# A change to a kernel

A Trainium2 kernel in raw Bass. Each change is traced through the code before it is run; then its result is given, and at the end why.

## The inputs

From the reference program:

~~~python
kernel_name = 'mk_decoder_postln_d2_seqx_r8_027c34'
~~~

The reference program's inputs, by name, type and shape:

~~~text
x: float32 [64, 64, 256]
ctx_2048: float32 [64, 64, 256]
mask_BxSx4224_bf0: bool [64, 64, 528]
mask_BxSxS2_ff0: float32 [64, 64, 64]
L0_attn_Wq: float32 [256, 256]
L0_attn_bq: float32 [256]
L0_attn_Wk: float32 [256, 256]
L0_attn_bk: float32 [256]
L0_attn_Wv: float32 [256, 256]
L0_attn_bv: float32 [256]
L0_attn_Wo: float32 [256, 256]
L0_attn_bo: float32 [256]
L0_attn_slopes: float32 [16]
L0_xattn_wq: float32 [256, 256]
L0_xattn_wk: float32 [256, 256]
L0_xattn_wv: float32 [256, 256]
L0_xattn_wo: float32 [256, 256]
L0_ffn_W1: float32 [1024, 256]
L0_ffn_B1: float32 [1024]
L0_ffn_W2: float32 [256, 1024]
L0_ffn_B2: float32 [256]
L1_attn_W_q: float32 [256, 256]
L1_attn_W_kv: float32 [256, 256]
L1_attn_W_o: float32 [256, 256]
L1_xattn_wq: float32 [256, 256]
L1_xattn_bq: float32 [256]
L1_xattn_wk: float32 [256, 256]
L1_xattn_bk: float32 [256]
L1_xattn_wv: float32 [256, 256]
L1_xattn_bv: float32 [256]
L1_xattn_wo: float32 [256, 256]
L1_xattn_bo: float32 [256]
L1_ffn_Wr: float32 [256, 8]
L1_ffn_Wg: float32 [8, 256, 176]
L1_ffn_Wu: float32 [8, 256, 176]
L1_ffn_Wd: float32 [8, 176, 256]
L1_ffn_Sg: float32 [256, 704]
L1_ffn_Su: float32 [256, 704]
L1_ffn_Sd: float32 [704, 256]
L1_ffn_Wsg: float32 [256, 1]
~~~

## The kernel

This version passes the check below. Parts that the changes do not touch are left out, as marked.

~~~python
from contextlib import ExitStack
import numpy as np
import concourse.bass as bass
# ... lines 4 to 9 stand in the diff
XY = mybir.AxisListType.XY
ABSMAX = bass.bass_isa.ReduceOp.absmax
BATCH, SEQ, D = 64, 64, 256
P = 128
NT = BATCH * SEQ // P
KC = D // P
H, HD = 16, 16
HQ = 4
F1 = 1024
E8, FE, FS = 8, 176, 704
NU = E8 + FS // FE
FH = NU * FE
NH = -(-FH // P)
QMAX = 127.0
# ... lines 24 to 30 stand in the diff
    return not isinstance(count, int) or count > 0
def apart(k, eng, *counts):
    for count in counts:
        if not isinstance(count, int):
            eng.compute_val(count)
    eng.wait_ge(k.filled, 2)
# ... lines 37 to 45 left out
def landed(u, parity, n):
    return 8 * n * (u - parity) + 16 * n
def live(t, s):
    return not isinstance(t, int) or 0 <= t - s < NT
def stage_rows(k, sp, t, p, staged, x_turned):
    if past(t - 1):
        sp.wait_ge(x_turned, t - 1)
    sp.dma_start(k.xs[:, p, :], k.x[:, t, :]).then_inc(staged[p], 16)
def declare(nc, ctx, io):
    def sb(name, shape, dt=F32):
        return ctx.enter_context(nc.sbuf_tensor(name, shape, dt))
    k = Named()
    k.nc, k.io, k.sb = nc, io, sb
    k.sem = lambda name: ctx.enter_context(nc.semaphore(name))
    k.ps = ctx.enter_context(nc.psum_tensor("ps", [P, 8, 512], F32))
    k.x = sb("x_res", [P, NT, D])
# ... lines 62 to 68 stand in the diff
    k.mask2 = sb("mask2", [P, 2])
    k.half = sb("minus_half", [P, 32])
    k.xs = sb("x_rows", [P, 2, D])
    k.xt1 = sb("x_turned", [P, KC, P])
    k.xtq = sb("x_turned_q", [P, KC, P], BF16)
    k.sc = sb("scores", [P, 2, H, SEQ])
    k.wide = k.sc[:].rearrange("p b h j -> p b (h j)")
    k.mx, k.ri = sb("row_max", [P, 2, H]), sb("row_inv", [P, H])
# ... lines 77 to 79 left out
    k.on, k.ot = sb("o_rows", [P, D]), sb("o_t", [P, KC, P])
    k.xt = sb("x_t", [P, 2, KC, 2, 2, SEQ])
# ... lines 82 to 87 left out
    k.ln_sum, k.ln_stats, k.ln_mv, k.ln_eps, k.ln_rstd, k.x_ready = (
        k.sem("ln_" + n) for n in ("sum", "stats", "mv", "eps", "rstd", "x_ready"))
    return k
def norm_stats(k, dve, ph, u, p):
    dve.wait_ge(k.ln_sum, ph * NT + u + 1)
# ... lines 93 to 96 left out
def norm_rstd(k, pool, ph, u, p):
    apart(k, pool, ph * NT + u + 1)
    pool.wait_ge(k.ln_mv, ph * NT + u + 1)
    pool.tensor_scalar(k.rstd[:, p, :], k.mv[:, p, 1:2], EPS, None, ALU.add).then_inc(k.ln_eps, 1)
    pool.wait_ge(k.ln_eps, ph * NT + u + 1)
    pool.tensor_tensor(k.rstd[:, p, :], k.rstd[:, p, :], k.half[:, 0:1], ALU.pow).then_inc(k.ln_rstd, 1)
def norm_apply(k, dve, ph, u, p, out):
    dve.wait_ge(k.ln_rstd, ph * NT + u + 1)
    dve.tensor_scalar(out, k.r[:, p, :], k.mv[:, p, 0:1], k.rstd[:, p, :], ALU.subtract,
# ... lines 106 to 123 stand in the diff
    k.w2q = sb("w2q", [P, F1 // P, D], BF16)
    k.b1, k.b2 = w("b1", [P, F1]), w("b2", [P, D])
    w1f = k.shared[:, 0:2048].rearrange("p (c n) -> p c n", c=KC)
    w2f = k.shared[:, 2048:4096].rearrange("p (c n) -> p c n", c=F1 // P)
    k.gmax, k.wscale = sb("gmax", [P, 2]), sb("wscale", [P, 2])
    amax, wrq = sb("amax", [P, 6]), sb("wrq", [P, 6])
    k.f_in, k.f_out = sb("f_in", [P, KC, 2 * D]), sb("f_out", [P, 3, D])
    k.tri = w("tri", [P, P])
    fnat = {n: k.shared[:, 4096 + 512 * i:4608 + 512 * i].rearrange("p (c n) -> p c n", c=KC)
            for i, n in enumerate(("f_wq", "f_wkv", "f_wo", "dft"))}
    idft = k.shared[:, 6144:6912].rearrange("p (c n) -> p c n", c=KC)
    k.c1 = {n: w("c1_" + n, [P, KC, D]) for n in ("wk", "wv")}
# ... lines 136 to 139 left out
    cnat = [k.shared[:, 6912:7424].rearrange("p (c n) -> p c n", c=KC),
            k.shared[:, 7424:7936].rearrange("p (c n) -> p c n", c=KC)]
    wsr = sb("wsr", [P, 4])
# ... lines 143 to 189 stand in the diff
        e.wait_ge(s_ws, 1)
        e.reciprocal(wrq[:, 2:6], wsr[:]).then_inc(s_ws, 1)
        e.wait_ge(s_ws, 2)
        for j in range(4):
            e.tensor_scalar(cnat[j // 2][:, j % 2, :], cnat[j // 2][:, j % 2, :], wrq[:, 2 + j:3 + j], ROUND,
                            ALU.mult, ALU.add).then_inc(s_q, 1)
            e.tensor_scalar(diag[:, j, :], k.ident[:], wsr[:, j:j + 1], None, ALU.mult).then_inc(s_q, 1)
        e.wait_ge(s_gm, 1)
        e.reciprocal(wrq[:, 0:2], k.gmax[:]).then_inc(s_ws, 1)
        done(e.tensor_scalar(k.wscale[:], k.gmax[:], 1.0 / (QMAX * QMAX), None, ALU.mult))
        e.wait_ge(s_ws, 3)
        e.tensor_scalar(wrq[:, 0:2], wrq[:, 0:2], QMAX, None, ALU.mult).then_inc(s_ws, 1)
        e.wait_ge(s_ws, 4)
        e.tensor_scalar(w1f, w1f, wrq[:, 0:1], ROUND, ALU.mult, ALU.add).then_inc(s_q, 1)
        e.tensor_scalar(w2f, w2f, wrq[:, 1:2], ROUND, ALU.mult, ALU.add).then_inc(s_q, 1)
# ... lines 205 to 207 left out
        for j in range(2):
            e.wait_ge(s_tr, j + 1)
            done(e.tensor_scalar((k.c1_wqq, k.c1_woq)[j][:].rearrange("p c (o n) -> p c o n", o=KC),
                                 k.ps[:, j, :].rearrange("p (o c n) -> p c o n", o=KC, c=KC),
                                 ROUND, None, ALU.subtract))
        e.wait_ge(s_mm, 1)
        done(e.tensor_scalar(k.c1_sq[:], k.ps[:, 2, 0:D], 0.25, None, ALU.mult))
# ... lines 215 to 217 left out
            done(e.tensor_copy(k.f_in[:, :, D * i:D * i + D], k.ps[:, 3 + i, :].rearrange("p (c n) -> p c n", c=KC)))
        done(e.tensor_copy(k.f_out[:, 0:2, :], k.ps[:, 5, :].rearrange("p (c n) -> p c n", c=2)))
# ... lines 220 to 228 stand in the diff
            for o in range(KC):
                for c in range(KC):
                    m = e.transpose(k.ps[:, j, (o * KC + c) * P:(o * KC + c + 1) * P],
                                    cnat[j][:, o, c * P:(c + 1) * P], k.ident[:])
# ... lines 233 to 243 left out
                m = e.matmul(k.ps[:, 5 + c // 2, c % 2 * D:(c % 2 + 1) * D], idft[:, f, c * P:(c + 1) * P],
                             fnat["f_wo"][:, f, :], start=(f == 0), stop=(f == KC - 1))
# ... lines 246 to 254 stand in the diff
    name = f"h{ph}_"
    if not cross:
        k.heads = Named()
        (k.heads.kproj, k.heads.vproj, k.heads.q_out, k.heads.k_out, k.heads.v_out, k.heads.scored,
# ... lines 259 to 261 left out
            k.sem("h_" + n) for n in ("kproj", "vproj", "q_out", "k_out", "v_out", "scored", "biased", "maxed",
# ... lines 263 to 266 left out
    if cross:
        cs = Named()
        (cs.o_out, cs.v_bias, cs.o_max, cs.o_scale, cs.o_inv, cs.y_scaled) = (
            k.sem("hc_" + n) for n in ("o_out", "v_bias", "o_max", "o_scale", "o_inv", "y_scaled"))
    loaded = [k.sem(name + "loaded_even"), k.sem(name + "loaded_odd")]
    S, PT, QK, V, O, Y = ps[:, 0:2, :], ps[:, 2:4, :], ps[:, 4, :], ps[:, 5, :], ps[:, 6, 0:272], ps[:, 7, :]
    O = O.rearrange("p (g n) -> p g n", g=8)
    OT, YY = Y[:, 0:D], Y[:, D:2 * D]
    wk, wv = (k.c1["wk"], k.c1["wv"]) if cross else (k.a0["wk"], k.a0["wv"])
    bk = k.c1_bk if cross else k.a0_bk
    n_in = 3 if cross else 1
    def sync(e):
        def step(t, p):
            if live(t, 0):
                if past(t - 1):
                    e.wait_ge(s.vproj, base + t - 1)
                if cross:
                    if past(t - 1):
                        e.wait_ge(s.scored, base + t - 1)
                    if past(t - 1):
                        e.wait_ge(s.biased, base + t - 1)
                e.dma_start(k.xt[:, p], io["ctx_t" if cross else "x_t"][t]).then_inc(loaded[p], 16)
                if cross:
                    e.wait_ge(k.q_ready, NT)
                    e.dma_start(k.qt[:, p], k.q_all[:, t]).then_inc(loaded[p], 16)
                    e.dma_start(k.msk[:, p], io["mask"][t]).then_inc(loaded[p], 16)
        over_tiles(e, 4, step)
    def tensor(e):
        def step(t, p):
            q = 1 - p
            if live(t, 1):
# ... lines 298 to 303 left out
                for rg in range(2):
                    for c in range(KC):
                        for bt in range(2):
                            rows = slice(64 * rg, 64 * rg + 64)
# ... lines 308 to 409 left out
    def vector(e):
        def step(t, p):
# ... lines 412 to 439 left out
            if live(t, 3):
# ... lines 441 to 445 left out
                else:
                    e.tensor_tensor(k.r[:, q, :], YY, k.x[:, t - 3, :], ALU.add).then_inc(k.ln_sum, 1)
            if live(t, 2):
# ... lines 449 to 452 left out
                e.tensor_tensor(k.on[:].rearrange("p (g h d) -> p g h d", g=8, h=2),
                                O[:, :, 0:32].rearrange("p g (h d) -> p g h d", h=2), inv, ALU.mult).then_inc(s.o_norm, 1)
            if live(t, 3) and cross:
                e.wait_ge(cs.y_scaled, t - 2)
                e.tensor_tensor(k.r[:, q, :], k.r[:, q, :], k.x[:, t - 3, :], ALU.add).then_inc(k.ln_sum, 1)
            if live(t, 2) and cross:
                e.wait_ge(s.o_norm, base + t - 1)
                e.tensor_tensor(k.on[:], k.on[:], k.c1_bv[:], ALU.add).then_inc(cs.v_bias, 1)
                e.wait_ge(cs.v_bias, t - 1)
                e.tensor_reduce(k.om[:, p, 0:1], k.on[:], X, ALU.max, apply_absolute_value=True).then_inc(cs.o_max, 1)
# ... lines 463 to 469 left out
            if live(t, 2) and cross:
                e.wait_ge(cs.o_inv, t - 1)
                e.tensor_scalar(k.on[:], k.on[:], k.om[:, p, 2:3], ROUND, ALU.mult, ALU.add).then_inc(cs.o_out, 1)
        over_tiles(e, 4, step)
    def gpsimd(e):
        def step(t, p):
            q = 1 - p
            if live(t, 1):
                e.wait_ge(s.maxed, base + t)
                e.tensor_tensor(k.sc[:, q], k.sc[:, q], k.mx[:, q].unsqueeze(2).broadcast_to([P, H, SEQ]),
                                ALU.subtract).then_inc(s.shifted, 1)
            if live(t, 3):
                norm_rstd(k, e, ph, t - 3, q)
# ... lines 483 to 488 stand in the diff
    return {"sync": sync, "gpsimd": gpsimd, "vector": vector, "tensor": tensor, "scalar": scalar}
def quantised_queries(k, ph):
# ... lines 491 to 493 left out
    (s.maxed, s.scaled, s.inverted, s.rounded, s.turned, s.xt_out, s.projected, s.dequant, s.q_rows, s.q_turned) = (
        k.sem("qq_" + n) for n in ("maxed", "scaled", "inverted", "rounded", "turned", "xt_out", "projected",
        "dequant", "q_rows", "q_turned"))
    k.q_ready = k.sem("q_ready")
    XT, Q, QT = ps[:, 0, 0:D], ps[:, 1, 0:D], ps[:, 2, 0:D]
    def vector(e):
        if past(b):
            e.wait_ge(k.x_ready, b)
        def step(t, p):
            q = 1 - p
            if live(t, 0):
                if past(t - 1):
                    e.wait_ge(s.rounded, t - 1)
                e.tensor_reduce(k.om[:, p, 0:1], k.x[:, t, :], X, ALU.max, apply_absolute_value=True).then_inc(s.maxed, 1)
                e.wait_ge(s.maxed, t + 1)
                if past(t - 1):
                    e.wait_ge(s.dequant, t - 1)
                e.tensor_scalar(k.om[:, p, 1:2], k.om[:, p, 0:1], 1.0 / QMAX, QEPS, ALU.mult,
                                ALU.max).then_inc(s.scaled, 1)
                e.wait_ge(s.scaled, t + 1)
                e.reciprocal(k.om[:, p, 2:3], k.om[:, p, 1:2]).then_inc(s.inverted, 1)
                e.wait_ge(s.inverted, t + 1)
                if past(t - 1):
                    e.wait_ge(s.turned, t - 1)
                e.tensor_scalar(k.xs[:, p, :], k.x[:, t, :], k.om[:, p, 2:3], ROUND, ALU.mult,
                                ALU.add).then_inc(s.rounded, 1)
            if live(t, 1):
                e.wait_ge(s.projected, t)
                if past(t - 2):
                    e.wait_ge(s.q_turned, t - 2)
                e.scalar_tensor_tensor(out=k.r[:, q, :], in0=Q, scalar=k.om[:, q, 1:2], in1=k.c1_sq[:],
                                       op0=ALU.mult, op1=ALU.mult).then_inc(s.dequant, 1)
                e.wait_ge(s.dequant, t)
                e.tensor_tensor(k.r[:, q, :], k.r[:, q, :], k.c1_bq[:], ALU.add).then_inc(s.q_rows, 1)
        over_tiles(e, 2, step)
# ... lines 529 to 566 left out
def wide_attention(k, ph):
    nc, io, sb, ps = k.nc, k.io, k.sb, k.ps
# ... lines 569 to 575 left out
    s.ctx = [k.sem("wa_ctx_even"), k.sem("wa_ctx_odd")]
# ... lines 577 to 581 left out
    XT, V, S, PT, O, Y = (ps[:, 0, 0:D], ps[:, 2, :], ps[:, 3, 0:P], ps[:, 4, 0:P], ps[:, 5, 0:D],
                          ps[:, 6, 0:D])
    QK = (ps[:, 1, 0:D], ps[:, 7, 0:D])
    W, SCALE = k.c0, D ** -0.5
    def sync(e):
        if past(b):
            e.wait_ge(k.x_ready, b)
        def step(t, p):
            q = 1 - p
            if live(t, 0):
                stage_rows(k, e, t, p, s.staged, s.x_turned)
            if live(t, 1):
                if past(t - 2):
                    e.wait_ge(s.scored, t - 2)
                for c in range(KC):
                    e.dma_start(kk[:, q, c, :, 0, :], io["ctx_t"][t - 1, :, c, :, 0, :]).then_inc(s.ctx[q], 16)
                if past(t - 2):
                    e.wait_ge(s.weighed, t - 2)
                e.dma_start(vv[0:SEQ, q], io["ctx"][t - 1]).then_inc(s.ctx_v[q], 16)
        over_tiles(e, 4, step)
# ... lines 602 to 701 left out
    def vector(e):
        def step(t, p):
            q = 1 - p
            if live(t, 2):
                e.wait_ge(s.scored, t - 1)
                e.tensor_reduce(st[:, p, 0:1], S, X, ALU.max).then_inc(s.maxed, 1)
                e.wait_ge(s.maxed, t - 1)
                e.tensor_scalar(st[:, p, 1:2], st[:, p, 0:1], -SCALE, None, ALU.mult).then_inc(s.negated, 1)
            if live(t, 4):
                norm_apply(k, e, ph, t - 4, p, k.x[:, t - 4, :])
            if live(t, 3):
                e.wait_ge(s.exped, t - 2)
                e.reciprocal(st[:, q, 3:4], st[:, q, 2:3]).then_inc(s.inverted, 1)
            if live(t, 1):
                e.wait_ge(s.qk, t)
                if past(t - 2):
                    e.wait_ge(s.scored, t - 2)
                for c in range(KC):
                    m = e.tensor_copy(kk[:, q, c, :, 1, :], QK[1][:, c * P:(c + 1) * P].rearrange(
                        "p (b j) -> p b j", b=2))
                m.then_inc(s.k_out, 1)
            if live(t, 3):
                e.wait_ge(s.weighed, t - 2)
                if past(t - 3):
                    e.wait_ge(s.y_done, t - 3)
                e.tensor_copy(k.ot[:], O.rearrange("p (c n) -> p c n", c=KC)).then_inc(s.o_out, 1)
                e.wait_ge(s.y_done, t - 2)
                e.wait_ge(s.inverted, t - 2)
                e.scalar_tensor_tensor(out=k.r[:, q, :], in0=Y, scalar=st[:, q, 3:4], in1=k.x[:, t - 3, :],
                                       op0=ALU.mult, op1=ALU.add).then_inc(k.ln_sum, 1)
                norm_stats(k, e, ph, t - 3, q)
        over_tiles(e, 4, step)
    return {"sync": sync, "gpsimd": gpsimd, "vector": vector, "tensor": tensor, "scalar": scalar}
def quantised_ffn(k, ph):
# ... lines 736 to 739 left out
        s.gelu, s.h_max, s.h_inv, s.h_scale, s.h_out_scale, s.h_rounded, s.h_turned, s.ht_a, s.y_done) = (
# ... lines 741 to 743 left out
    ht = k.shared[:, 3968:4480].bitcast(BF16).rearrange("p (c n) -> p c n", c=F1 // P)
    fs = k.sb("ffn_scales", [P, 2, 8])
    XT, HB, HT, Y = ps[:, 0, 0:D], ps[:, 1:3, :], ps[:, 3:5, :], ps[:, 5, 0:D]
# ... lines 747 to 806 left out
    def tensor(e):
        def step(t, p):
# ... lines 809 to 833 left out
            if live(t, 0):
                e.wait_ge(s.rounded, t + 1)
                if past(t):
                    e.wait_ge(s.xt_out, t)
                for c in range(KC):
                    m = e.transpose(XT[:, c * P:(c + 1) * P], k.xs[:, p, c * P:(c + 1) * P], k.ident[:])
                m.then_inc(s.x_turned, 1)
        over_tiles(e, 4, step)
        e.wait_ge(k.x_ready, b + NT)
    def scalar(e):
        def step(t, p):
# ... lines 845 to 848 left out
            if live(t, 2):
                e.wait_ge(s.h_turned, t - 1)
# ... lines 851 to 854 left out
            if live(t, 0):
                e.wait_ge(s.x_turned, t + 1)
                if past(t):
                    e.wait_ge(s.hidden, t)
                nc.scalar.activation(k.xtq[:], XT.rearrange("p (c n) -> p c n", c=KC), ACT.Copy,
                                     bias=-ROUND).then_inc(s.xt_out, 1)
        over_tiles(e, 4, step)
    return {"gpsimd": gpsimd, "vector": vector, "tensor": tensor, "scalar": scalar}
def fourier_attention(k, ph):
# ... lines 864 to 866 left out
    (s.x_turned, s.xt_out, s.projected, s.squared, s.norm2, s.root, s.inv, s.normed, s.q_turned, s.qt_out,
        s.cumulated, s.p_main, s.p_cross, s.p_sum, s.y_done) = (
        k.sem("fa_" + n) for n in ("x_turned", "xt_out", "projected", "squared", "norm2", "root", "inv",
        "normed", "q_turned", "qt_out", "cumulated", "p_main", "p_cross", "p_sum", "y_done"))
    n2 = k.sb("norms", [P, 2, 2 * H])
# ... lines 872 to 877 stand in the diff
    A = (ps[:, 1, :], ps[:, 5, :])
    def sync(e):
        if past(b):
            e.wait_ge(k.x_ready, b)
# ... lines 882 to 887 stand in the diff
            q = 1 - p
            if live(t, 2):
# ... lines 890 to 892 left out
                e.tensor_tensor(pr[:, p, 2, :], cr[:, 0, :], cr[:, 1, :], ALU.add).then_inc(s.p_sum, 1)
# ... lines 894 to 896 left out
    def tensor(e):
        def step(t, p):
            q = 1 - p
            if live(t, 1):
                e.wait_ge(s.xt_out, t)
# ... lines 902 to 906 left out
            if live(t, 0):
                e.wait_ge(s.staged[p], landed(t, p, 1))
                if past(t):
                    e.wait_ge(s.xt_out, t)
                for c in range(KC):
                    m = e.transpose(XT[:, c * P:(c + 1) * P], k.xs[:, p, c * P:(c + 1) * P], k.ident[:])
                m.then_inc(s.x_turned, 1)
# ... lines 914 to 928 left out
            if live(t, 3):
                e.wait_ge(s.p_main, t - 2)
                e.wait_ge(s.p_sum, t - 2)
                if past(b + t - 3):
                    e.wait_ge(k.ln_sum, b + t - 3)
                for c in range(3):
                    m = e.matmul(Y, pr[:, q, c, :], k.f_out[:, c, :], start=(c == 0), stop=(c == 2))
# ... lines 936 to 938 left out
    def scalar(e):
        def step(t, p):
            q = 1 - p
            if live(t, 1):
                e.wait_ge(s.projected, t)
# ... lines 944 to 949 stand in the diff
                    e.wait_ge(s.projected, t)
                nc.scalar.copy(k.xt1[:], XT.rearrange("p (c n) -> p c n", c=KC)).then_inc(s.xt_out, 1)
# ... lines 952 to 954 left out
            if live(t, 2):
# ... lines 956 to 960 left out
                nc.scalar.copy(k.qt[:, 0], QT.rearrange("p (c n) -> p c n", c=KC)).then_inc(s.qt_out, 1)
        over_tiles(e, 4, step)
    def vector(e):
        def step(t, p):
            q = 1 - p
            if live(t, 1):
                e.wait_ge(s.squared, t)
                e.tensor_reduce(n2[:, q].rearrange("p (s h) -> p s h", s=2),
                                sq.rearrange("p (s r h) -> p s h r", s=2, h=H), X, ALU.add).then_inc(s.norm2, 1)
            if live(t, 2):
                e.wait_ge(s.qt_out, t - 1)
                e.wait_ge(s.cumulated, t - 1)
                if past(t - 3):
                    e.wait_ge(s.y_done, t - 3)
                if past(t - 2):
                    e.wait_ge(s.p_sum, t - 2)
                e.tensor_tensor(cr[:, 0, :], k.qt[:, 0, 0, :], C[:, P:D], ALU.mult).then_inc(s.p_cross, 1)
                e.tensor_tensor(cr[:, 1, :], k.qt[:, 0, 1, :], C[:, 0:P], ALU.mult).then_inc(s.p_cross, 1)
                e.tensor_tensor(pr[:, p, 0:2, :], k.qt[:, 0], C.rearrange("p (c n) -> p c n", c=2),
                                ALU.mult).then_inc(s.p_main, 1)
            if live(t, 4):
                norm_apply(k, e, ph, t - 4, p, k.x[:, t - 4, :])
            if live(t, 1):
                e.wait_ge(s.root, t)
                e.reciprocal(n2[:, q], n2[:, q]).then_inc(s.inv, 1)
                e.wait_ge(s.inv, t)
                if past(t - 2):
                    e.wait_ge(s.cumulated, t - 2)
# ... lines 989 to 994 stand in the diff
                norm_stats(k, e, ph, t - 3, q)
        over_tiles(e, 4, step)
    return {"sync": sync, "gpsimd": gpsimd, "vector": vector, "tensor": tensor, "scalar": scalar}
def router(k, ph):
    nc, sb, ps = k.nc, k.sb, k.ps
    b = ph * NT
    s = Named()
    (s.x_turned, s.xt_out, s.logit, s.exped) = (
        k.sem("ro_" + n) for n in ("x_turned", "xt_out", "logit", "exped"))
    s.logged, s.chain, k.coef_ready = k.sem("ro_logged"), k.sem("ro_chain"), k.sem("coef_ready")
    s.staged = [k.sem("ro_staged_even"), k.sem("ro_staged_odd")]
    NE = E8 + 1
    lg = sb("logits", [P, NT, NE])
    k.coef = sb("coef", [P, NT, NE])
    w8 = [k.wide[:, i // 2, 256 * (i % 2):256 * (i % 2) + 256].rearrange("p (t e) -> p t e", e=E8) for i in range(4)]
    m1, rank = sb("router_max", [P, NT]), k.rank
    XT, L = ps[:, 0, 0:D], ps[:, 1, 0:NE]
    xt = (k.xt1, k.ot)
    def sync(e):
        if past(b):
            e.wait_ge(k.x_ready, b)
        def step(t, p):
            if live(t, 0):
                stage_rows(k, e, t, p, s.staged, s.x_turned)
        over_tiles(e, 1, step)
    def tensor(e):
        def step(t, p):
            q = 1 - p
            if live(t, 0):
                e.wait_ge(s.staged[p], landed(t, p, 1))
                if past(t):
                    e.wait_ge(s.xt_out, t)
                for c in range(KC):
                    m = e.transpose(XT[:, c * P:(c + 1) * P], k.xs[:, p, c * P:(c + 1) * P], k.ident[:])
                m.then_inc(s.x_turned, 1)
            if live(t, 1):
                e.wait_ge(s.xt_out, t)
# ... lines 1032 to 1038 left out
    def scalar(e):
        def step(t, p):
            if live(t, 0):
# ... lines 1042 to 1044 left out
                nc.scalar.copy(xt[p][:], XT.rearrange("p (c n) -> p c n", c=KC)).then_inc(s.xt_out, 1)
# ... lines 1046 to 1048 left out
        nc.scalar.activation(k.coef[:, :, E8], lg[:, :, E8], ACT.Exp, scale=-1.0).then_inc(s.exped, 1)
    def vector(e):
        n = [0]
        def link(ins):
            n[0] += 1
            ins.then_inc(s.chain, 1)
            e.wait_ge(s.chain, n[0])
        def step(t, p):
            if live(t, 0):
                e.wait_ge(s.logit, t + 1)
                e.tensor_copy(lg[:, t, :], L).then_inc(s.logged, 1)
        over_tiles(e, 1, step)
        e.wait_ge(s.logged, NT)
        wide = [P, NT, E8]
        m = m1[:].unsqueeze(2).broadcast_to(wide)
        by_rank = rank[:].unsqueeze(1).broadcast_to(wide)
        pr, w, one, two = w8
        link(e.tensor_reduce(m1[:], lg[:, :, 0:E8], X, ALU.max))
        link(e.tensor_tensor(pr, lg[:, :, 0:E8], m, ALU.subtract))
        e.wait_ge(s.exped, 2)
        link(e.tensor_reduce(m1[:], pr, X, ALU.add))
        link(e.reciprocal(m1[:], m1[:]))
        link(e.tensor_tensor(pr, pr, m, ALU.mult))
        link(e.tensor_scalar(k.coef[:, :, E8], k.coef[:, :, E8], 1.0, None, ALU.add))
        link(e.reciprocal(k.coef[:, :, E8], k.coef[:, :, E8]))
        link(e.tensor_copy(w, pr))
        for mark in (one, two):
            link(e.tensor_reduce(m1[:], w, X, ALU.max))
            link(e.tensor_tensor(mark, w, m, ALU.is_equal))
            link(e.tensor_tensor(mark, mark, by_rank, ALU.mult))
            link(e.tensor_reduce(m1[:], mark, X, ALU.max))
            link(e.tensor_tensor(mark, mark, m, ALU.is_equal))
# ... lines 1081 to 1095 stand in the diff
    co = k.sb("coef_tile", [P, 2, E8 + 1])
    act = k.shared[:, 6400:7104].rearrange("p (q u n) -> p q u n", q=2, u=2)
    out = k.shared[:, 7104:7616].rearrange("p (q n) -> p q n", q=2)
    XT, Y = ps[:, 0, 0:D], ps[:, 7, 0:D]
    GU = [ps[:, 1:3, :], ps[:, 3:5, :]]
    HT = [ps[:, 5, :], ps[:, 6, :]]
# ... lines 1102 to 1108 stand in the diff
                norm_rstd(k, e, ph, t - 2, p)
        over_tiles(e, 3, step)
    def tensor(e):
        def step(t, p):
            q = 1 - p
            for j in range(PAIRS):
                if live(t, 1):
                    if j == 0:
                        e.wait_ge(s.xt_out, t)
# ... lines 1118 to 1148 stand in the diff
                    m.then_inc(s.h_turned, 1)
        over_tiles(e, 3, step)
    def scalar(e):
        def step(t, p):
            for j in range(PAIRS):
                if live(t, 1):
# ... lines 1155 to 1172 stand in the diff
        def step(t, p):
            q = 1 - p
            for j in range(PAIRS):
                if live(t, 1):
                    e.wait_ge(s.silu, PAIRS * (t - 1) + j + 1)
                    if j == 0:
                        e.wait_ge(s.coef_in[q], landed(t - 1, q, 1))
                        if past(GROUPS * (t - 2)):
                            e.wait_ge(s.h_turned, GROUPS * (t - 2))
                    for u in range(2):
                        unit = 2 * j + u
                        e.scalar_tensor_tensor(out=h[:, q, unit * FE:(unit + 1) * FE], in0=act[:, j % 2, u, :],
# ... lines 1185 to 1197 stand in the diff
        e.wait_ge(k.coef_ready, 1)
        def step(t, p):
            q = 1 - p
            if live(t, 0):
                stage_rows(k, e, t, p, s.staged, s.x_turned)
                if past(NU * (t - 1)):
                    e.wait_ge(s.hidden, NU * (t - 1))
                e.dma_start(co[:, p], k.coef[:, t, :]).then_inc(s.coef_in[p], 16)
            if live(t, 3):
                e.wait_ge(k.x_ready, b + t - 2)
                e.dma_start(io["out"][t - 3], out[:, q, :]).then_inc(s.stored[q], 16)
        over_tiles(e, 3, step)
# ... lines 1210 to 1220 stand in the diff
        @block.sync
        def _(e):
            for st in stages:
# ... lines 1224 to 1226 left out
        def _(e):
            for st in stages:
# ... lines 1229 to 1248 left out
def constants():
    i = np.arange(P)
    c = {"ident": np.eye(P), "mask4": (i[:, None] // HD) % HQ == np.arange(HQ)[None],
# ... lines 1252 to 1254 left out
         "rank": np.tile(E8 - np.arange(E8), (P, 1))}
# ... lines 1256 to 1270 left out
def layouts(a):
    def wt(w):
        return w.T.reshape(-1, P, w.shape[0]).transpose(1, 0, 2)
    def nat(w):
        return w.reshape(-1, P, w.shape[1]).transpose(1, 0, 2)
    def col(v):
        return v.reshape(-1, P).T
    def row(v):
        return np.broadcast_to(v[None], (P, v.shape[0]))
    def tiles_t(x):
        x = x.reshape(NT, 2, SEQ, KC, P).transpose(0, 4, 3, 1, 2)[:, :, :, :, None]
        return np.broadcast_to(x, (NT, P, KC, 2, 2, SEQ))
    o = head_order()
    x, ctx = a["x"].reshape(-1, D), a["ctx_2048"].reshape(-1, D)
# ... lines 1285 to 1292 stand in the diff
        "mask": a["mask_BxSxS2_ff0"].reshape(NT, P, SEQ),
        "a0_wq": wt(a["L0_attn_Wq"]), "a0_wk": wt(a["L0_attn_Wk"]), "a0_wv": wt(a["L0_attn_Wv"][o]),
        "a0_wo": wt(a["L0_attn_Wo"][:, o]), "a0_bq": col(a["L0_attn_bq"]), "a0_bk": col(a["L0_attn_bk"]),
        "a0_bv": col(a["L0_attn_bv"][o]), "a0_bo": row(a["L0_attn_bo"]),
        "slopes": row(a["L0_attn_slopes"].reshape(KC, 2, HQ).transpose(1, 0, 2).reshape(-1)),
        "c0_wq": wt(a["L0_xattn_wq"]), "c0_wk": wt(a["L0_xattn_wk"]), "c0_wv": wt(a["L0_xattn_wv"]),
        "c0_wo": wt(a["L0_xattn_wo"]),
        "w1": wt(a["L0_ffn_W1"]), "w2": wt(a["L0_ffn_W2"]), "b1": row(a["L0_ffn_B1"]), "b2": row(a["L0_ffn_B2"]),
        "f_wq": nat(a["L1_attn_W_q"]), "f_wkv": nat(a["L1_attn_W_kv"]), "f_wo": wt(a["L1_attn_W_o"]),
# ... lines 1302 to 1309 stand in the diff
    return out
def kernel(**inputs):
# ... lines 1312 to 1314 left out
    arrays = layouts({n: np.asarray(v) for n, v in inputs.items()})
    io = {n: nc.dram_tensor(f"in_{n}", a.shape, mybir.dt.from_np(a.dtype), kind="ExternalInput").ap()
          for n, a in arrays.items()}
    io["out"] = nc.dram_tensor("out_0", (NT, P, D), F32, kind="ExternalOutput").ap()
# ... lines 1319 to 1321 left out
~~~

## The check

Each version is built for the chip and then run in the instruction-level simulator with its race detector on. The run must end, and the outputs must be finite and agree with the reference within bounds. A version can fail by a data race, a semaphore race, a deadlock, NaN or inf, wrong values, a read of memory that it has not written, or a refusal by the build. The simulator fills memory that was never written with NaN and refuses most reads of bytes that still belong to an earlier tile.

## Change 1, to the kernel above

~~~diff
--- before.py
+++ after.py
@@ -4,6 +4,7 @@
 from concourse import mybir
 from concourse.alu_op_type import AluOpType as ALU
 F32 = mybir.dt.float32
+F16 = mybir.dt.float16
 BF16 = mybir.dt.bfloat16
 ACT = mybir.ActivationFunctionType
 X = mybir.AxisListType.X
@@ -24,7 +25,10 @@
 QEPS = 1e-8
 EPS = 1e-5
 ROUND = 1.5 * 2.0 ** 23
-N_READY = 16
+N_FIRST, N_READY = 4, 16
+GW, EW = KC * NU * 2 * FE, KC * NU * 2 * FE + NH * D
+EC = EW // NT
+X_SCALE, W_SCALE, H_SCALE = 2.0 ** 10, 2.0 ** 10, 2.0 ** 4
 class Named:
     pass
 def past(count):
@@ -62,7 +66,7 @@
     k.shared = sb("shared", [P, 8192])
     k.q_all = k.shared[:].rearrange("p (t c n) -> p t c n", t=NT, c=KC)
     k.h_rows = k.shared[:, 0:2 * FH].rearrange("p (b n) -> p b n", b=2)
-    k.h_t = k.shared[:, 2 * FH:2 * FH + NH * P].rearrange("p (c n) -> p c n", c=NH)
+    k.h_t = k.shared[:, 2 * FH:2 * FH + NH * P].bitcast(F16).rearrange("p (s c n) -> p s c n", s=2, c=NH)
     k.ident = sb("ident", [P, P])
     k.ones = sb("ones", [P, P])
     k.mask4 = sb("mask4", [P, HQ])
@@ -106,18 +110,18 @@
                       ALU.mult).then_inc(k.x_ready, 1)
 def setup(k):
     nc, io, sb = k.nc, k.io, k.sb
-    s_ld, s_ld2, s_fill = k.sem("w_loaded"), k.sem("x_loaded"), k.sem("filled")
+    s_ld, s_rest, s_fill = k.sem("w_loaded"), k.sem("w_rest_loaded"), k.sem("filled")
+    k.x_first, k.x_rest = k.sem("x_first_loaded"), k.sem("x_rest_loaded")
     k.filled = s_fill
-    k.s_ld2 = s_ld2
-    loads = []
-    def w(name, shape):
+    first, loads = [], []
+    def w(name, shape, to=loads):
         t = sb("w_" + name, shape)
-        loads.append((t, io[name]))
+        to.append((t, io[name]))
         return t
-    k.a0 = {n: w("a0_" + n, [P, KC, D]) for n in ("wq", "wk", "wv", "wo")}
-    k.a0_bq, k.a0_bk, k.a0_bv = (w("a0_" + n, [P, KC]) for n in ("bq", "bk", "bv"))
-    k.a0_bo = w("a0_bo", [P, D])
-    slopes, dist = w("slopes", [P, H]), w("dist", [P, SEQ])
+    k.a0 = {n: w("a0_" + n, [P, KC, D], first) for n in ("wq", "wk", "wv", "wo")}
+    k.a0_bq, k.a0_bk, k.a0_bv = (w("a0_" + n, [P, KC], first) for n in ("bq", "bk", "bv"))
+    k.a0_bo = w("a0_bo", [P, D], first)
+    slopes, dist = w("slopes", [P, H], first), w("dist", [P, SEQ], first)
     k.alibi = sb("alibi", [P, H, SEQ])
     k.c0 = {n: w("c0_" + n, [P, KC, D]) for n in ("wq", "wk", "wv", "wo")}
     k.w1q = sb("w1q", [P, KC, F1], BF16)
@@ -143,47 +147,58 @@
     diag = sb("diag", [P, 4, P])
     k.rank = w("rank", [P, E8])
     k.wr = w("wr", [P, KC, E8 + 1])
-    k.gu = w("gu", [P, KC, NU, 2 * FE])
-    k.dn = sb("w_dn", [P, NH, D])
+    k.w_hi, k.w_lo = sb("w_hi", [P, EW], F16), sb("w_lo", [P, EW], F16)
     loads += [(w1f, io["w1"]), (w2f, io["w2"]), (idft, io["idft"]),
               (cnat[0], io["c1_wq"]), (cnat[1], io["c1_wo"])]
     loads += [(fnat[n], io[n]) for n in fnat]
-    loads += [(k.ident, io["ident"]), (k.mask4, io["mask4"]), (k.mask2, io["mask2"])]
-    loads += [(k.dn[:, 0:NH - 1, :], io["dn"]), (k.dn[0:FH - (NH - 1) * P, NH - 1, :], io["dn_tail"])]
+    first += [(k.ident, io["ident"]), (k.mask4, io["mask4"]), (k.mask2, io["mask2"])]
     s_am, s_gm, s_ws, s_q, s_tr, s_ev = (k.sem("w_" + n) for n in
                                          ("absmax", "allmax", "scale", "quant", "turned", "done"))
     s_mm = k.sem("w_mm")
     k.w_done = s_ev
     NX = 8
-    n_loads = 16 * len(loads)
-    def load(sp):
+    def load(sp, pairs, loaded):
+        for dst, src in pairs:
+            sp.dma_start(dst if isinstance(dst, bass.AP) else dst[:], src).then_inc(loaded, 16)
+    def load_first(sp):
+        load(sp, first, s_ld)
         for i in range(NX):
-            n = NT // NX
-            sp.dma_start(k.x[:, n * i:n * (i + 1), :], io["x"][:, n * i:n * (i + 1), :]).then_inc(s_ld2, 16)
-        for dst, src in loads:
-            sp.dma_start(dst if isinstance(dst, bass.AP) else dst[:], src).then_inc(s_ld, 16)
-    def pool(e):
+            tiles = slice(NT // NX * i, NT // NX * (i + 1))
+            sp.dma_start(k.x[:, tiles, :], io["x"][:, tiles, :]).then_inc(k.x_rest if i else k.x_first, 16)
+    k.x_loads = NX - 1
+    def pool_first(e):
         e.memset(k.half[:], -0.5).then_inc(s_fill, 1)
         e.memset(k.ones[:], 1.0).then_inc(s_fill, 1)
-        e.wait_ge(s_am, 2)
-        e.partition_all_reduce(k.gmax[:], amax[:, 0:2], P, ABSMAX).then_inc(s_gm, 1)
-        e.wait_ge(s_ld2, 16 * NX)
+        e.wait_ge(s_ld, 16 * len(first))
         e.wait_ge(s_fill, 2)
     n_done = [0]
     def done(ins):
         ins.then_inc(s_ev, 1)
         n_done[0] += 1
-    def vector(e):
-        e.wait_ge(s_ld, n_loads)
-        e.tensor_reduce(amax[:, 0:1], w1f, XY, ALU.max, apply_absolute_value=True).then_inc(s_am, 1)
-        e.tensor_reduce(amax[:, 1:2], w2f, XY, ALU.max, apply_absolute_value=True).then_inc(s_am, 1)
-        e.tensor_reduce(amax[:, 2:4], cnat[0], X, ALU.max, apply_absolute_value=True).then_inc(s_am, 1)
-        e.tensor_reduce(amax[:, 4:6], cnat[1], X, ALU.max, apply_absolute_value=True).then_inc(s_am, 1)
+    def vector_first(e):
+        e.wait_ge(s_ld, 16 * len(first))
         for q in range(2):
             done(e.tensor_copy(k.vb[:, q, :, :, 32:34], k.mask2[:].unsqueeze(1).unsqueeze(1).broadcast_to([P, 2, 8, 2])))
         done(e.tensor_tensor(k.alibi[:], slopes[:].unsqueeze(2).broadcast_to([P, H, SEQ]),
                              dist[:].unsqueeze(1).broadcast_to([P, H, SEQ]), ALU.mult))
         done(e.tensor_scalar(k.a0_bq[:], k.a0_bq[:], 0.25, None, ALU.mult))
+        assert n_done[0] == N_FIRST
+    def tensor_first(e):
+        e.wait_ge(s_ld, 16 * len(first))
+        e.wait_ge(s_ev, N_FIRST)
+    def scalar_first(e):
+        load(e, loads, s_rest)
+        e.wait_ge(s_ld, 16 * len(first))
+        e.wait_ge(s_ev, N_FIRST)
+    def pool(e):
+        e.wait_ge(s_am, 2)
+        e.partition_all_reduce(k.gmax[:], amax[:, 0:2], P, ABSMAX).then_inc(s_gm, 1)
+    def vector(e):
+        e.wait_ge(s_rest, 16 * len(loads))
+        e.tensor_reduce(amax[:, 0:1], w1f, XY, ALU.max, apply_absolute_value=True).then_inc(s_am, 1)
+        e.tensor_reduce(amax[:, 1:2], w2f, XY, ALU.max, apply_absolute_value=True).then_inc(s_am, 1)
+        e.tensor_reduce(amax[:, 2:4], cnat[0], X, ALU.max, apply_absolute_value=True).then_inc(s_am, 1)
+        e.tensor_reduce(amax[:, 4:6], cnat[1], X, ALU.max, apply_absolute_value=True).then_inc(s_am, 1)
         done(e.tensor_scalar(k.c1_bq[:], k.c1_bq[:], 0.25, None, ALU.mult))
         e.wait_ge(s_am, 4)
         e.tensor_scalar(wsr[:], amax[:, 2:6], 1.0 / QMAX, QEPS, ALU.mult, ALU.max).then_inc(s_ws, 1)
@@ -220,9 +235,8 @@
         done(e.tensor_copy(k.f_out[:, 2, :], k.ps[:, 6, 0:D]))
         assert n_done[0] == N_READY
         e.wait_ge(s_ev, N_READY)
-        e.wait_ge(s_ld2, 16 * NX)
     def tensor(e):
-        e.wait_ge(s_ld, n_loads)
+        e.wait_ge(s_rest, 16 * len(loads))
         e.wait_ge(s_fill, 2)
         e.wait_ge(s_q, 8)
         for j in range(2):
@@ -246,9 +260,13 @@
         m.then_inc(s_mm, 1)
         e.wait_ge(k.w_done, N_READY)
     def scalar(e):
-        e.wait_ge(s_ld, n_loads)
+        e.wait_ge(s_rest, 16 * len(loads))
         e.wait_ge(k.w_done, N_READY)
-    return {"sync": load, "gpsimd": pool, "vector": vector, "tensor": tensor, "scalar": scalar}
+    def sync(e):
+        e.wait_ge(k.w_done, N_READY)
+    return ({"sync": load_first, "gpsimd": pool_first, "vector": vector_first, "tensor": tensor_first,
+             "scalar": scalar_first},
+            {"sync": sync, "gpsimd": pool, "vector": vector, "tensor": tensor, "scalar": scalar})
 def heads_attention(k, ph, cross):
     nc, io, sb, ps = k.nc, k.io, k.sb, k.ps
     b = ph * NT
@@ -483,6 +501,10 @@
             if live(t, 0):
                 if cross:
                     e.wait_ge(k.q_ready, NT)
+                elif isinstance(t, int) and t == 0:
+                    e.wait_ge(k.x_first, 16)
+                elif isinstance(t, int) and t == 4:
+                    e.wait_ge(k.x_rest, 16 * k.x_loads)
                 e.tensor_tensor(k.x[:, t, :], k.x[:, t, :], (k.c1_bo if cross else k.a0_bo)[:],
                                 ALU.add).then_inc(s.bias_in, 1)
         over_tiles(e, 4, step)
@@ -872,6 +894,9 @@
     qk = k.shared[:, 2304:3328].rearrange("p (q n) -> p q n", q=2)
     pr = k.shared[:, 3328:4096].rearrange("p (q c n) -> p q c n", q=2, c=3)
     cr = k.shared[:, 4096:4352].rearrange("p (c n) -> p c n", c=2)
+    s.w_in = [k.sem("fa_w_in_even"), k.sem("fa_w_in_odd")]
+    s.w_hi, s.w_lo = k.sem("fa_w_hi"), k.sem("fa_w_lo")
+    we = k.shared[:, 4352:4352 + 2 * EC].rearrange("p (q n) -> p q n", q=2)
     sq = k.wide[:, 0, 0:2 * D]
     s.staged = [k.sem("fa_staged_even"), k.sem("fa_staged_odd")]
     XT, QT, C, Y = ps[:, 0, 0:D], ps[:, 2, 0:D], ps[:, 3, 0:D], ps[:, 4, 0:D]
@@ -882,6 +907,9 @@
         def step(t, p):
             if live(t, 0):
                 stage_rows(k, e, t, p, s.staged, s.x_turned)
+                if past(t - 1):
+                    e.wait_ge(s.w_lo, t - 1)
+                e.dma_start(we[:, p, :], k.io["experts"][t]).then_inc(s.w_in[p], 16)
         over_tiles(e, 4, step)
     def gpsimd(e):
         def step(t, p):
@@ -944,6 +972,9 @@
                 if past(t - 1):
                     e.wait_ge(s.norm2, t - 1)
                 nc.scalar.activation(sq, A[q], ACT.Square).then_inc(s.squared, 1)
+                e.wait_ge(s.w_in[q], landed(t - 1, q, 1))
+                nc.scalar.activation(k.w_hi[:].rearrange("p (t n) -> p t n", t=NT)[:, t - 1, :], we[:, q, :], ACT.Copy,
+                                     scale=W_SCALE).then_inc(s.w_hi, 1)
             if live(t, 0):
                 e.wait_ge(s.x_turned, t + 1)
                 if past(t):
@@ -989,6 +1020,10 @@
                 inv = n2[:, q].rearrange("p (s h) -> p s h", s=2).unsqueeze(2).broadcast_to([P, 2, 16, H])
                 e.tensor_tensor(qk[:, q].rearrange("p (s r h) -> p s r h", s=2, h=H),
                                 A[q].rearrange("p (s r h) -> p s r h", s=2, h=H), inv, ALU.mult).then_inc(s.normed, 1)
+                e.wait_ge(s.w_hi, t)
+                e.scalar_tensor_tensor(out=k.w_lo[:].rearrange("p (t n) -> p t n", t=NT)[:, t - 1, :], in0=we[:, q, :],
+                                       scalar=W_SCALE, in1=k.w_hi[:].rearrange("p (t n) -> p t n", t=NT)[:, t - 1, :],
+                                       op0=ALU.mult, op1=ALU.subtract).then_inc(s.w_lo, 1)
             if live(t, 3):
                 e.wait_ge(s.y_done, t - 2)
                 e.tensor_tensor(k.r[:, q, :], Y, k.x[:, t - 3, :], ALU.add).then_inc(k.ln_sum, 1)
@@ -1081,15 +1116,15 @@
             link(e.tensor_tensor(w, w, mark, ALU.subtract))
         link(e.tensor_tensor(one, one, two, ALU.add))
         link(e.tensor_tensor(k.coef[:, :, 0:E8], pr, one, ALU.mult))
-        e.tensor_copy(m1[:], m1[:]).then_inc(k.coef_ready, 1)
+        e.tensor_scalar(k.coef[:], k.coef[:], H_SCALE / (X_SCALE * W_SCALE), None, ALU.mult).then_inc(k.coef_ready, 1)
     return {"sync": sync, "vector": vector, "tensor": tensor, "scalar": scalar}
 def experts(k, ph):
     nc, io, ps = k.nc, k.io, k.ps
     b = ph * NT
     s = Named()
-    (s.x_turned, s.xt_out, s.gate_up, s.silu, s.hidden, s.h_turned, s.ht_out, s.down) = (
-        k.sem("ex_" + n) for n in ("x_turned", "xt_out", "gate_up", "silu", "hidden",
-        "h_turned", "ht_out", "down"))
+    (s.x_turned, s.xt_out, s.xl_out, s.gate_up, s.silu, s.hidden, s.h_turned, s.ht_out, s.hl_out, s.down) = (
+        k.sem("ex_" + n) for n in ("x_turned", "xt_out", "xl_out", "gate_up", "silu", "hidden",
+        "h_turned", "ht_out", "hl_out", "down"))
     s.staged = [k.sem("ex_staged_even"), k.sem("ex_staged_odd")]
     s.coef_in = [k.sem("ex_coef_in_even"), k.sem("ex_coef_in_odd")]
     s.stored = [k.sem("ex_stored_even"), k.sem("ex_stored_odd")]
@@ -1102,7 +1137,11 @@
     PAIRS, GROUPS = NU // 2, -(-NH // 4)
     chunks = [[(n, min(P, FH - n * P)) for n in range(4 * g, min(4 * g + 4, NH))] for g in range(GROUPS)]
     h, ht = k.h_rows, k.h_t
-    xt = (k.xt1, k.ot)
+    xt = [buf[:].rearrange("p c n -> p (c n)").bitcast(F16).rearrange("p (s c n) -> p s c n", s=2, c=KC)
+          for buf in (k.xt1, k.ot)]
+    gu = [part[:, 0:GW].rearrange("p (i u n) -> p i u n", i=KC, u=NU) for part in (k.w_hi, k.w_lo)]
+    dn = [part[:, GW:EW].rearrange("p (n d) -> p n d", n=NH) for part in (k.w_hi, k.w_lo)]
+    PARTS = ((0, 0), (0, 1), (1, 0))
     def gpsimd(e):
         def step(t, p):
             if live(t, 2):
@@ -1118,31 +1157,36 @@
                     if past(NU * (t - 1) + 2 * j - 2):
                         e.wait_ge(s.hidden, NU * (t - 1) + 2 * j - 2)
                     for u in range(2):
-                        for i in range(KC):
-                            m = e.matmul(GU[j % 2][:, u, 0:2 * FE], xt[q][:, i, :], k.gu[:, i, 2 * j + u, :],
-                                         start=(i == 0), stop=(i == KC - 1))
+                        for a, c in PARTS:
+                            if (j, u, a) == (0, 0, 1):
+                                e.wait_ge(s.xl_out, t)
+                            for i in range(KC):
+                                m = e.matmul(GU[j % 2][:, u, 0:2 * FE], xt[q][:, a, i, :], gu[c][:, i, 2 * j + u, :],
+                                             start=(a + c + i == 0), stop=(a == 1 and i == KC - 1))
                     m.then_inc(s.gate_up, 1)
                 if live(t, 0) and j == 2:
                     e.wait_ge(s.staged[p], landed(t, p, 1))
                     if past(t):
-                        e.wait_ge(s.xt_out, t)
+                        e.wait_ge(s.xl_out, t)
                     for c in range(KC):
                         m = e.transpose(XT[:, c * P:(c + 1) * P], k.xs[:, p, c * P:(c + 1) * P], k.ident[:])
                     m.then_inc(s.x_turned, 1)
                 if live(t, 2) and j >= 1:
                     g = j - 1
-                    e.wait_ge(s.ht_out, GROUPS * (t - 2) + g + 1)
+                    e.wait_ge(s.hl_out, GROUPS * (t - 2) + g + 1)
                     if g == 0:
                         if past(b + t - 2):
                             e.wait_ge(k.ln_sum, b + t - 2)
                     for n, rows in chunks[g]:
-                        m = e.matmul(Y, ht[0:rows, n, :], k.dn[0:rows, n, :], start=(n == 0), stop=(n == NH - 1))
+                        for a, c in PARTS:
+                            m = e.matmul(Y, ht[0:rows, a, n, :], dn[c][0:rows, n, :], start=(n + a + c == 0),
+                                         stop=(a == 1 and n == NH - 1))
                     m.then_inc(s.down, 1)
                 if live(t, 2) and j < GROUPS:
                     apart(k, e, NU * (t - 1), GROUPS * (t - 2) + j - 1)
                     e.wait_ge(s.hidden, NU * (t - 1))
                     if past(GROUPS * (t - 2) + j - 1):
-                        e.wait_ge(s.ht_out, GROUPS * (t - 2) + j - 1)
+                        e.wait_ge(s.hl_out, GROUPS * (t - 2) + j - 1)
                     for n, rows in chunks[j]:
                         m = e.transpose(HT[j % 2][0:rows, (n - 4 * j) * P:(n - 4 * j + 1) * P],
                                         h[:, p, n * P:n * P + rows], k.ident[:])
@@ -1155,18 +1199,20 @@
                     e.wait_ge(s.gate_up, PAIRS * (t - 1) + j + 1)
                     if past(NU * (t - 1) + 2 * j - 2):
                         e.wait_ge(s.hidden, NU * (t - 1) + 2 * j - 2)
-                    nc.scalar.activation(act[:, j % 2], GU[j % 2][:, :, 0:FE], ACT.Silu).then_inc(s.silu, 1)
+                    nc.scalar.activation(act[:, j % 2], GU[j % 2][:, :, 0:FE], ACT.Silu,
+                                         scale=1.0 / (X_SCALE * W_SCALE)).then_inc(s.silu, 1)
                 if live(t, 0) and j == 2:
                     e.wait_ge(s.x_turned, t + 1)
                     if past(PAIRS * (t - 1)):
                         e.wait_ge(s.gate_up, PAIRS * (t - 1))
-                    nc.scalar.copy(xt[p][:], XT.rearrange("p (c n) -> p c n", c=KC)).then_inc(s.xt_out, 1)
+                    nc.scalar.activation(xt[p][:, 0], XT.rearrange("p (c n) -> p c n", c=KC), ACT.Copy,
+                                         scale=X_SCALE).then_inc(s.xt_out, 1)
                 if live(t, 2) and j < GROUPS:
                     e.wait_ge(s.h_turned, GROUPS * (t - 2) + j + 1)
                     if past(GROUPS * (t - 3) + j + 1):
                         e.wait_ge(s.down, GROUPS * (t - 3) + j + 1)
                     n0, nn, rows = chunks[j][0][0], len(chunks[j]), chunks[j][0][1]
-                    nc.scalar.copy(ht[0:rows, n0:n0 + nn, :], HT[j % 2][0:rows, 0:nn * P].rearrange(
+                    nc.scalar.copy(ht[0:rows, 0, n0:n0 + nn, :], HT[j % 2][0:rows, 0:nn * P].rearrange(
                         "p (n i) -> p n i", n=nn)).then_inc(s.ht_out, 1)
         over_tiles(e, 3, step)
     def vector(e):
@@ -1185,13 +1231,23 @@
                                                scalar=co[:, q, min(unit, E8):min(unit, E8) + 1],
                                                in1=GU[j % 2][:, u, FE:2 * FE], op0=ALU.mult,
                                                op1=ALU.mult).then_inc(s.hidden, 1)
+                if live(t, 2) and j < GROUPS:
+                    e.wait_ge(s.ht_out, GROUPS * (t - 2) + j + 1)
+                    n0, nn, rows = chunks[j][0][0], len(chunks[j]), chunks[j][0][1]
+                    e.tensor_tensor(ht[0:rows, 1, n0:n0 + nn, :], HT[j % 2][0:rows, 0:nn * P].rearrange(
+                        "p (n i) -> p n i", n=nn), ht[0:rows, 0, n0:n0 + nn, :], ALU.subtract).then_inc(s.hl_out, 1)
+                if live(t, 0) and j == 2:
+                    e.wait_ge(s.xt_out, t + 1)
+                    e.scalar_tensor_tensor(out=xt[p][:, 1], in0=XT.rearrange("p (c n) -> p c n", c=KC), scalar=X_SCALE,
+                                           in1=xt[p][:, 0], op0=ALU.mult, op1=ALU.subtract).then_inc(s.xl_out, 1)
                 if live(t, 3) and j == 0:
                     if past(t - 4):
                         e.wait_ge(s.stored[q], landed(t - 5, q, 1))
                     norm_apply(k, e, ph, t - 3, q, out[:, q, :])
             if live(t, 2):
                 e.wait_ge(s.down, GROUPS * (t - 1))
-                e.tensor_tensor(k.r[:, p, :], Y, k.x[:, t - 2, :], ALU.add).then_inc(k.ln_sum, 1)
+                e.scalar_tensor_tensor(out=k.r[:, p, :], in0=Y, scalar=1.0 / (H_SCALE * W_SCALE), in1=k.x[:, t - 2, :],
+                                       op0=ALU.mult, op1=ALU.add).then_inc(k.ln_sum, 1)
                 norm_stats(k, e, ph, t - 2, p)
         over_tiles(e, 4, step)
     def sync(e):
@@ -1210,11 +1266,11 @@
         for stored in s.stored:
             e.wait_ge(stored, 8 * NT)
     return {"sync": sync, "gpsimd": gpsimd, "vector": vector, "tensor": tensor, "scalar": scalar}
-STAGES = 7
 def decoder_kernel(nc, io):
     with ExitStack() as ctx:
         k = declare(nc, ctx, io)
-        stages = [setup(k), heads_attention(k, 0, False), wide_attention(k, 1), quantised_ffn(k, 2),
+        prepare_first, prepare = setup(k)
+        stages = [prepare_first, heads_attention(k, 0, False), prepare, wide_attention(k, 1), quantised_ffn(k, 2),
                   fourier_attention(k, 3), quantised_queries(k, 4), heads_attention(k, 4, True),
                   router(k, 5), experts(k, 5)]
         block = ctx.enter_context(nc.Block())
@@ -1285,8 +1341,8 @@
     up = np.concatenate([a["L1_ffn_Wu"].transpose(1, 0, 2), a["L1_ffn_Su"].reshape(D, NU - E8, FE)], 1)
     gate = np.concatenate([a["L1_ffn_Wg"].transpose(1, 0, 2), a["L1_ffn_Sg"].reshape(D, NU - E8, FE)], 1)
     gu = np.concatenate([gate, up], 2).reshape(KC, P, NU, 2 * FE).transpose(1, 0, 2, 3)
-    dn = np.concatenate([a["L1_ffn_Wd"].reshape(-1, D), a["L1_ffn_Sd"]], 0)
-    main = (NH - 1) * P
+    dn = np.concatenate([a["L1_ffn_Wd"].reshape(-1, D), a["L1_ffn_Sd"], np.zeros((NH * P - FH, D), np.float32)], 0)
+    moe = np.concatenate([gu.reshape(P, GW), nat(dn).reshape(P, EW - GW)], 1)
     out = {
         "x": x.reshape(NT, P, D).transpose(1, 0, 2), "x_t": tiles_t(x), "ctx_t": tiles_t(ctx),
         "ctx": ctx.reshape(NT, 2, SEQ, D).transpose(0, 2, 1, 3),
@@ -1302,8 +1358,8 @@
         "c1_wq": nat(a["L1_xattn_wq"]), "c1_wo": nat(a["L1_xattn_wo"][:, o]), "c1_wk": wt(a["L1_xattn_wk"]),
         "c1_wv": wt(a["L1_xattn_wv"][o]), "c1_bk": col(a["L1_xattn_bk"]), "c1_bq": row(a["L1_xattn_bq"]),
         "c1_bv": row(a["L1_xattn_bv"][o]), "c1_bo": row(a["L1_xattn_bo"]),
-        "wr": nat(np.concatenate([a["L1_ffn_Wr"], a["L1_ffn_Wsg"]], 1)), "gu": gu,
-        "dn": nat(dn[:main]), "dn_tail": dn[main:],
+        "wr": nat(np.concatenate([a["L1_ffn_Wr"], a["L1_ffn_Wsg"]], 1)),
+        "experts": moe.reshape(P, NT, EC).transpose(1, 0, 2),
     }
     out = {n: np.ascontiguousarray(v) for n, v in out.items()}
     out.update(constants())
~~~

### Trace

1. Hunks in order.
- Constants: `F16`, `N_FIRST = 4`, GW, EW, EC, three scales.
- `k.h_t`: the same bytes of `shared`, viewed as F16 with a hi/lo axis.
- `setup`: loads split into `first` (`s_ld`) and `loads` (`s_rest`, issued from ACT); x split into `x_first`/`x_rest`; `k.w_hi`, `k.w_lo` replace `k.gu`, `k.dn`; two stage dictionaries returned.
- Heads gpsimd: waits on `x_first` at t == 0 and `x_rest` at t == 4.
- Fourier: `we` in `shared`, semaphores `w_in`, `w_hi`, `w_lo`; sync loads, ACT makes hi, vector makes lo.
- Router: last instruction scales `k.coef`.
- Experts: F16 `xt`, `ht`, three products, semaphores `xl_out`, `hl_out`; banks 0 to 7.
- Stage list: `prepare` moves behind heads phase 0. Layouts: `experts` array.

2. Sizes. NU = 8 + 4 = 12, FH = 2112, NH = 17, GW = 2·12·352 = 8448, EW = 8448 + 4352 = 12800, EC = 400. Old weights took 33792 + 17408 = 51200 bytes per partition; the new pair takes 2·12800·2 = 51200. Growth is nil. `h_t` occupies columns 4224 to 6400: 2176 fp32 = 4352 F16 = 2·17·128. `act` starts at 6400. On the host, `nat(dn)` of 2176 rows gives [128, 17, 256], and [128, 12800] becomes [32, 128, 400], matching `we[:, p, :]`.

3. Start of phase 0. Does vector use `k.alibi` or `k.vb` before they are complete, since `vector_first` ends with no wait? The Trainium skill, on VectorE, says a same-engine read after write needs a semaphore. `vector_first` has 2 + 1 + 1 = 4 `done` calls, equal to N_FIRST. Tensor and scalar both run `e.wait_ge(s_ev, N_FIRST)` before their first work; attention scores come from tensor, so a vector bias add that waits for scores inherits the order. The vector lines are left out, but the dependence on a PE result is inherent to adding a bias to scores.

4. Is `k.ones` read in phase 0 by tensor, which lost its `s_fill` wait there? The heads code uses `mask2` columns in `vb` as denominators; the `prepare` tensor keeps `e.wait_ge(s_fill, 2)`. Pool itself waits `s_fill` 2 before reading `k.half`. Nothing printed reads `ones` early.

5. x tiles. NX = 8, so each DMA covers 4 tiles: `x_first` covers 0 to 3, and `x_rest` receives 7·16 = 112 = `16 * k.x_loads`. Is the t == 4 wait emitted? It needs t = 4 as a Python int under `over_tiles(e, 4, step)`, whose body is left out. Printed uses give a pattern: the second argument covers the largest offset in `past`: router 1 with `past(t - 1)`, queries 2 with `past(t - 2)`, experts vector 4 with `past(t - 4)` although its deepest `live` is 3. That is consistent with integer steps through t = depth inclusive, though it does not prove it. If t = 4 were a register, tiles 4 onward would be added without a wait. This remains the one unprinted dependence.

6. Rest loads during phase 0. They write `shared` (0 to 7936) and their own tensors. Heads uses `shared` through `q_all` only under `cross`. Phase 0 weights, `ident`, masks, `slopes` and `dist` are all in `first`. No overlap is printed.

7. `prepare` after phase 0. Can PE transpose into banks 0, 1 while heads readers are active? PE waits `s_q >= 8`, incremented by vector after its whole phase 0 program; the last `norm_apply` depends on every ACT evacuation. Pool waits `s_am`, which follows vector's `s_rest` wait. The other four wait for N_READY before wide attention. The total of `done` calls is the old one in two parts, so 16 stands.

8. Fourier staging. `we` is columns 4352 to 5152, past `cr`, which ends at 4352. Phase 2's `ht` (3968 to 4480) overlaps, but sync first waits `x_ready` 96, after all of phase 2. Trips: t = 0 and 1 load without a reuse wait; t = 2 waits `w_lo` 1, tile 0 finished; t = 31 waits 30, tile 29 finished in slot 1. ACT waits `landed(t - 1, q, 1)`: tile 0 gives 16, tile 2 gives 32. Vector waits `w_hi` t, then writes lo and increments.

9. Cycle there? Sync at t needs vector step t - 1, which handles tile t - 2 and older; ACT step t needs a load needing `w_lo` of tile t - 3. No edge points forward. Phase 4 reuses all of `shared`, but the last `w_lo` (vector step 32) precedes vector's last norm work of the phase in program order.

10. Scales. Gate and up carry 2^20; Silu multiplies by 2^-20. Coefficients carry 16/2^20 = 2^-16, so `h` carries 2^4. Down carries 2^14, removed by `1.0 / (H_SCALE * W_SCALE)`. All nine coefficient columns are scaled, after a `link` has waited. F16 holds |x| < 64 and |h| < 4094; x is a layer-norm output. Three products leave an error near 2^-22.

11. Accumulation flags. Gate/up: `a + c + i == 0` starts once per (j, u); the last matmul is (1, 0) with i = 1. Each u has its own bank, with 352 columns. Down starts at n = 0, a = c = 0 and stops at n = 16, a = 1. `dn` row padding is zero and `rows` = 64 at n = 16, so unwritten `ht` rows are not read. F16 pairs match on both operands.

12. `xt`. ACT writes hi after `gate_up` 6(t - 1), so tile t - 2's reads are finished. Vector waits `xt_out` t + 1, reads bank 0 and writes lo; PE refills bank 0 after `xl_out` t. ACT and vector therefore never read bank 0 together. PE waits `xl_out` at (0, 0, 1), before the first lo read; that order covers `w_lo` too, since its writer is the same vector queue phases earlier.

13. `ht` and banks 5, 6. Vector waits `ht_out` 5(t - 2) + j + 1 before reading the bank, so ACT is finished with it. PE refills at j with `hl_out` 5(t - 2) + j - 1. Is j = 0 one short, as group 4 of the previous tile used bank 5? PE waited `hl_out` 5(t - 3) + 5 = 5(t - 2) for `down` at the previous step's j = 5. That closes it. Lo writes inherit ACT's `down` wait through `ht_out`.

14. Deadlock in experts at a middle step, j = 2. PE: gate_up 2, x transposes (`xl_out` of the previous tile), down 1 (hl 1), h transposes 2. ACT: silu 2, xt hi, ht 2. Vector: hidden 2, hl 2, then xl. Each item needs only earlier ones in this list; vector does not need xl before hl. At j = 5, down 4 needs hl 4, issued at vector j = 4. The last step drains likewise.

15. Operands. Each new vector instruction has at most one PSUM tensor and writes SBUF; GpSimd gains no PSUM access.

16. The riskiest new access is the phase 0 add on `k.x` tiles 4 onward, closed by `e.wait_ge(k.x_rest, 16 * k.x_loads)` provided t = 4 is peeled, which the depth arguments favour. Everything else closes on printed lines. The forecast is a pass; the alternative is a data race on `k.x`.

Verdict before the run: it passes the check (chance of passing: 80 in 100).

### Result

The version passed the check.

## Why change 1 passed

A near version failed with a data race:

~~~text
RaceCondition: Single-core race (core 0)
WRITE(shared) without proper synchronization with prior op READ(shared) which is DVE instruction #325, but this WRITE is only synchronized with DVE instructions through #324. The current op is SDMA packets on HWDGE queue of SP (qSPDynamicHW) engines 0,1,2,3,4,5,6,7,8,9,10,11,12,13,14,15 (#55 on engine 0).
Prior Instruction I-2216 : DVE TensorReduce wait:S[w_rest_loaded]>=384 out=[dt.float32@amax_set:[[6, 128], [1, 1]]] in=[dt.float32@shared_set:[[8192, 128], [1024, 2], [1, 1024]]] op=AluOpType.max axis=AxisListType.XY apply_absolute_value=True  update:S[w_absmax]++1
[cut]
~~~

From that version to this one:

~~~diff
--- before.py
+++ after.py
@@ -263,7 +263,9 @@
         e.wait_ge(s_rest, 16 * len(loads))
         e.wait_ge(k.w_done, N_READY)
+    def sync(e):
+        e.wait_ge(k.w_done, N_READY)
     return ({"sync": load_first, "gpsimd": pool_first, "vector": vector_first, "tensor": tensor_first,
              "scalar": scalar_first},
-            {"gpsimd": pool, "vector": vector, "tensor": tensor, "scalar": scalar})
+            {"sync": sync, "gpsimd": pool, "vector": vector, "tensor": tensor, "scalar": scalar})
 def heads_attention(k, ph, cross):
     nc, io, sb, ps = k.nc, k.io, k.sb, k.ps
~~~

The split moves the weight preparation behind self-attention, so its vector program still reads `shared` when SP could already be in `wide_attention`. The place that could most easily break is SP. Before its first loads there its only gate is `e.wait_ge(k.x_ready, b)` with b = 32, which is met once the last `norm_apply` of phase 0 finishes; the `prepare` reads come after it in the vector queue.

The near version's second dictionary has no `sync` entry. Its message fits: an SP DMA writes `shared`, ordered only after DVE #324, while #325 is the reduce over `w1f` (2 by 1024 from the start of `shared`), waiting `w_rest_loaded` >= 384. The DMA is likely a `kk` or `vv` load of wide attention; their declarations are left out.

The added `e.wait_ge(k.w_done, N_READY)` holds SP for 16 vector completions. `vector` waits `s_am` 4 before its later work, so all four reduces have finished. The last copies follow `s_mm`, after PE has read its natural-layout operands. Only then can SP write `shared`.

The rule comes from the message and the code. The Trainium skill agrees: engines run independently, and order between them comes only from semaphores.

On a chip. No chip run of this version is shown, and a pass in the simulator leaves that open.

The trace in hindsight. The forecast was right. Step 7 decided it in one clause, "The other four wait for N_READY", without naming SP's writes to `shared`; step 16 chose the `k.x` add as riskiest instead. Step 12 is false in "that order covers `w_lo` too": part (0, 1) reads `gu[1]`, which is `w_lo`, before the `xl_out` wait at a = 1. One cover that holds is SP's `coef_ready` wait, through `staged` and `xt_out`. Step 16's "Everything else closes on printed lines" is false: step 3 itself rests on left-out vector lines. Steps 4 and 5 rest on left-out code as well, step 5 on a guess about `over_tiles`, and so does step 7 in "the last `norm_apply` depends on every ACT evacuation". Step 5's "This remains the one unprinted dependence" is therefore false too. The pass settles for the simulator the doubts over `alibi`, `ones` and the `x_rest` wait.

To carry over. When a preparation stage is moved between two compute stages, check that every queue on which the next stage reuses a buffer it reads, the DMA-issuing one included, is ordered after those reads, by its own wait or an inherited one, before it does so; a semaphore of the earlier stage does not cover those reads.
